# A change to a kernel

A Trainium2 kernel in raw Bass. Each change is traced through the code before it is run; then its result is given, and at the end why.

## The inputs

From the reference program:

~~~python
kernel_name = 'mk_prb_d1_jaxref_r4_e9b5a7'
_drawn_inputs = setup_inputs
def setup_inputs(seed: int=0):
    np.random.seed(seed)
    _w = jnp.asarray
    def _L0_attn_setup():
        import jax, jax.numpy as jnp
        import numpy as np
        D_MODEL = 256
        N_HEAD = 16
        SEQ = 512
        BATCH = 2
        key = jax.random.key(seed)
        x = jax.random.normal(key, (BATCH, SEQ, D_MODEL), dtype=jnp.float32)
        return {'x': x}
    _L0_attn_in = _L0_attn_setup()
    def _L0_ffn_setup():
        import jax, jax.numpy as jnp
        import numpy as np
        LORA_DIM = 16
        LORA_TOKEN_INDEX = 1
        B, S, D, H = (4, 512, 256, 1024)
        key = jax.random.key(seed)
        ks = jax.random.split(key, 6)
        x = jax.random.normal(ks[0], (B, S, D), dtype=jnp.float32)
        W1 = jax.random.normal(ks[1], (H, D), dtype=jnp.float32) * 0.02
        b1 = jnp.zeros((H,), dtype=jnp.float32)
        W2 = jax.random.normal(ks[2], (D, H), dtype=jnp.float32) * 0.02
        b2 = jnp.zeros((D,), dtype=jnp.float32)
        scale = jnp.asarray(0.001, dtype=jnp.float32)
        return {'x': x, 'W1': W1, 'b1': b1, 'W2': W2, 'b2': b2, 'scale': scale}
    _L0_ffn_in = _L0_ffn_setup()
    _d = {'L0_attn_x': _L0_attn_in['x'], 'L0_ffn_W1': _L0_ffn_in['W1'], 'L0_ffn_b1': _L0_ffn_in['b1'], 'L0_ffn_W2': _L0_ffn_in['W2'], 'L0_ffn_b2': _L0_ffn_in['b2'], 'L0_ffn_scale': _L0_ffn_in['scale']}
    _x0 = _d['L0_attn_x']
    _d['L0_attn_x'] = jax.random.normal(jax.random.fold_in(jax.random.key(seed), 1), (8, 1024, 256), dtype=_x0.dtype)
    del _x0
    return _d
def setup_inputs(seed=0):
    import zlib
    import numpy as np
    out = dict(_drawn_inputs(seed))
    spreads = {'L0_ffn_b1': (0.0, 0.313), 'L0_ffn_b2': (0.0, 0.1)}
    factors = {}
    for name, (base, spread) in spreads.items():
        noise = np.random.default_rng([zlib.crc32(name.encode()), seed]).standard_normal(out[name].shape)
        drawn = base * np.exp(spread * noise) if base else spread * noise
        out[name] = jnp.asarray(drawn.astype(out[name].dtype))
    for name, factor in factors.items():
        out[name] = (out[name] * factor).astype(out[name].dtype)
    return out
~~~

## The kernel

This version passes the check below.

~~~python
from contextlib import ExitStack
import concourse.bass as bass
from concourse import mybir
FP32 = mybir.dt.float32
FP32R = mybir.dt.float32r
FP16 = mybir.dt.float16
I32 = mybir.dt.int32
ALU = mybir.AluOpType
ACT = mybir.ActivationFunctionType
B, S, D, HID = 8, 1024, 256, 1024
P = 128
HEADS, HD = 16, 16
NT = S // P
DT = D // P
MT = HID // P
BANK = 512
GH = 4
GROUPS = HEADS // GH
VW = 32
QSCALE = 1024.0
EXP_SCALE = HD ** -0.5 / QSCALE ** 2
EPS = 1e-5
CHUNK = 512
TB = CHUNK // P
NLORA = 4
HEAD_ROWS = 4 * HD
SLOTS = [
    [(0, 0, 512)],
    [(1, 128, 384), (3, 384, 128)],
    [(0, 512, 512)],
    [(2, 256, 256), (6, 768, 256)],
    [(1, 512, 512)],
    [(4, 512, 512)],
    [(2, 512, 512)],
    [(5, 640, 384), (7, 896, 128)],
    [(3, 512, 512)],
]
NS = len(SLOTS)
HALF_DONE = (3, NS - 1)
SEQ = NS * GROUPS
ALL = B * SEQ
RING = 3
assert all(sum(n for _, _, n in segs) == BANK for segs in SLOTS)
assert sum(n for segs in SLOTS for _, _, n in segs) == sum(S - P * kb for kb in range(NT))
def columns(i):
    at = 0
    for kb, q0, n in SLOTS[i]:
        yield kb, q0, n, at, q0 == kb * P
        at += n
DIAG = [sum(c[4] for c in columns(i)) for i in range(NS)]
def masks_before(slot):
    return 2 * (slot // NS * sum(DIAG) + sum(DIAG[:slot % NS]))
PAIRS = SEQ // 2
BEHIND = {
    0: [("ffn1", 0, 0, 1)],
    1: [("ffn1", 0, 1, 2)],
    2: [("ffn1", 0, 2, MT)],
    3: [("ffn2", 0, 0, 8)],
    4: [("ffn2", 0, 8, 16)],
    5: [("ffn2", 0, 16, 24)],
    6: [("ffn2", 0, 24, 32)],
    7: [("ffn2", 0, 32, 40)],
    8: [("ffn2", 0, 40, 48)],
    9: [("ffn1", 1, 0, 1)],
    10: [("ffn1", 1, 1, 2)],
    11: [("ffn1", 1, 2, MT)],
    12: [("ffn2", 1, 0, 8)],
    13: [("ffn2", 1, 8, 16)],
    14: [("ffn2", 1, 16, 24)],
    15: [("ffn2", 1, 24, 32)],
    16: [("ffn2", 1, 32, 40)],
    17: [("ffn2", 1, 40, 48)],
}
FIRST_AHEAD = [("ffn1", 0, 0, 1)]
FIRST_BEHIND = {
    **BEHIND,
    0: [("ffn1", 0, 1, MT)],
    1: [("ffn2", 0, 0, 6)],
    2: [("ffn2", 0, 6, 12)],
    3: [("ffn2", 0, 12, 18)],
    4: [("ffn2", 0, 18, 24)],
    5: [("ffn2", 0, 24, 30)],
    6: [("ffn2", 0, 30, 36)],
    7: [("ffn2", 0, 36, 42)],
    8: [("ffn2", 0, 42, 48)],
}
def bursts(b):
    return (2, 11) if b else (0, 11)
HALF_PASSES = 3 * MT
FFN2_PASSES = DT * HALF_PASSES
HROWS = P // 2
LN_STATS, LN_RSTD, LN_APPLY, TURN_XN, SPLIT_PAIR, ADD_B2 = 2, 3, (3, 4), (4, 6), (10, 10), (7, 7)
SCALE_ODD, ADD_M1, SPLIT_XT, SPLIT_M1, ADD_M2, COPY_V, SPLIT_M2 = 9, 9, 11, 13, 15, 16, (17, 0)
FIRST_B2 = 4
PIECES = 4
XT_USES = 4
EARLY = (4, 4)
GELUS = 4
def early_before(b, c):
    return sum(EARLY) * b + sum(EARLY[:c])
def ahead(b, p):
    return FIRST_AHEAD if (b, p) == (0, 0) else ()
def behind(b, p):
    return (BEHIND if b else FIRST_BEHIND).get(p, ())
def heads_of(g):
    return slice(2 * GH * (g // 2) + g % 2, 2 * GH * (g // 2 + 1), 2)
def _uses():
    had, end = [0, 0], {}
    for b in range(B):
        for p in range(PAIRS):
            for what, c, first, until in (*ahead(b, p), *behind(b, p)):
                if what == "ffn1":
                    for m in range(first, until):
                        end[what, b, c, m] = m % 2, had[m % 2], len(end)
                        had[m % 2] += 1
                elif until == FFN2_PASSES:
                    end[what, b, c] = None, tuple(had), len(end)
                    had = [n + 1 for n in had]
    return end
USE = _uses()
assert len(USE) == B * (2 * MT + 2)
STACK_DMAS = 2 + GH
STORE_DMAS = 3
QUARTERS = P // VW
OUT_DMAS = QUARTERS * DT * 2
def attention_ffn(nc, x, w1t, w2t, b1, b2, scale, out):
    ctx = ExitStack()
    with ctx:
        def sb(name, shape, dt=FP32):
            return ctx.enter_context(nc.sbuf_tensor(name, shape, dt))
        def pb(name, shape):
            return ctx.enter_context(nc.psum_tensor(name, shape, FP32))
        def sem(name):
            return ctx.enter_context(nc.semaphore(name))
        k_dram = nc.dram_tensor("k_dram", [B, HEADS, HD, 2, S], FP16, kind="Internal").ap()
        q_dram = nc.dram_tensor("q_dram", [B, HEADS, HD, 2, 2, S], FP16, kind="Internal").ap()
        xt_dram = nc.dram_tensor("xt_dram", [B, 2, P, NT // 2, DT, QUARTERS, VW], FP32, kind="Internal").ap()
        even_dram = nc.dram_tensor("even_dram", [B, 2 * NLORA, D], FP32, kind="Internal").ap()
        q_stack = sb("q_stack", [P, 2, 2, S], FP16)
        k_stack = sb("k_stack", [P, 2, 2, S], FP16)
        probs = sb("probs", [P, RING, GH, BANK])
        v_ones = sb("v_ones", [P, NT, HEADS, VW])
        xn = sb("xn", [P, NT, D])
        xt_w2 = sb("xt_w2", [P, DT * S])
        xt = xt_w2[:, :].rearrange("p (t s) -> p t s", t=DT)
        w2 = xt_w2[:, :].rearrange("p (t o) -> p t o", t=MT)
        w1 = sb("w1", [P, DT, HID])
        xt_hi = sb("xt_hi", [P, DT, S], FP32R)
        xt_lo = sb("xt_lo", [P, DT, S], FP32R)
        xt_pair = sb("xt_pair", [P, 2, DT, S], FP16)
        w1_hi = sb("w1_hi", [P, DT, HID], FP32R)
        w1_lo = sb("w1_lo", [P, DT, HID], FP32R)
        w2_hi = sb("w2_hi", [P, MT, D], FP32R)
        w2_lo = sb("w2_lo", [P, MT, D], FP32R)
        xn_turned = sb("xn_turned", [P, NT // 2, DT, QUARTERS, VW])
        gelu = sb("gelu", [P, GELUS, CHUNK])
        g_hi = sb("g_hi", [P, MT, CHUNK], FP32R)
        g_lo = sb("g_lo", [P, MT, CHUNK], FP32R)
        even = sb("even", [P, 2 * NLORA, D])
        odd = sb("odd", [P, DT, 2 * NLORA])
        acc = sb("acc", [P, 2, DT, S // VW, VW])
        o_sb = sb("o_sb", [P, BANK])
        rden = sb("rden", [P, BANK // VW, 1])
        stats = sb("stats", [P, NT, 6])
        mean_var = sb("mean_var", [P, NT, 2])
        var_eps = sb("var_eps", [P, NT, 1])
        rstd = sb("rstd", [P, NT, 1])
        newton = sb("newton", [P, NT, 1])
        ident = xn_turned[:, 0, 0, :, :].rearrange("p k r -> p (k r)")
        b1_sb = sb("b1_sb", [P, MT])
        b2_sb = sb("b2_sb", [P, DT, VW])
        scale_sb = sb("scale_sb", [P, 1])
        scores = pb("scores", [P, 2, 2 * BANK])
        o_ps = pb("o_ps", [P, 2, BANK])
        work = pb("work", [P, 2, BANK])
        consts_in, b1_in = sem("consts_in"), sem("b1_in")
        ident_zero, ident_made, v_ones_made = sem("ident_zero"), sem("ident_made"), sem("v_ones_made")
        x_in = [sem(f"x_in{i}") for i in range(4)]
        acc_in = [sem("acc_in0"), sem("acc_in1")]
        w1_in, w2_in = sem("w1_in"), sem("w2_in")
        turned, turned_out = sem("turned"), sem("turned_out")
        xt_in = [sem("xt_in0"), sem("xt_in1")]
        stacks_in = [sem("stacks_in0"), sem("stacks_in1")]
        even_out, even_in, out_stored = sem("even_out"), sem("even_in"), sem("out_stored")
        xn_half_ready = sem("xn_half_ready")
        first_t, first_hi, first_lo = sem("first_t"), sem("first_hi"), sem("first_lo")
        first_xt_hi, first_xt_lo = sem("first_xt_hi"), sem("first_xt_lo")
        first_w1 = sem("first_w1")
        first_rows, first_even = sem("first_rows"), sem("first_even")
        first_stacks = sem("first_stacks")
        sel_zero, sel_made, spread = sem("sel_zero"), sem("sel_made"), sem("spread")
        pair_out = [sem(f"pair_out{t}") for t in range(DT)]
        scores_ready, exp_done, masked, pv_done = sem("scores_ready"), sem("exp_done"), sem("masked"), sem("pv_done")
        o_evac = [sem("o_evac0"), sem("o_evac1")]
        work_ready = sem("work_ready")
        work_free = [sem("work_free0"), sem("work_free1")]
        g_split, m2_added, gelu_early = sem("g_split"), sem("m2_added"), sem("gelu_early")
        w1_ready, w2_ready = sem("w1_ready"), sem("w2_ready")
        xn_ready, pair_ready, xt_split, v_ready = sem("xn_ready"), sem("pair_ready"), sem("xt_split"), sem("v_ready")
        o_added, ffn_added, w2_half_free = sem("o_added"), sem("ffn_added"), sem("w2_half_free")
        chain = sem("chain")
        block = ctx.enter_context(nc.Block())
        sel = q_stack[:, 1, :, :].rearrange("p u s -> p (u s)")[:, 0:8 * P].rearrange("p (k u a m) -> p k u a m", k=2, u=2, a=2)
        first_bank = [work[:, 0, :], work[:, 1, :], o_ps[:, 0, :], o_ps[:, 1, :]]
        def x_quarter(eng, b, i):
            blocks = slice(NT // 4 * i, NT // 4 * (i + 1))
            eng.dma_start(xn[:, blocks, :], x[b, :, :].rearrange("(t p) d -> p t d", p=P)[:, blocks, :])\
               .then_inc(x_in[i], 16)
        def acc_quarter(eng, b, j):
            eng.dma_start(acc[VW * j:VW * (j + 1), b % 2, :, :, :],
                          x[b, :, :].rearrange("(a r) (t j c) -> j r t a c", r=VW, t=DT, j=QUARTERS)[j]).then_inc(acc_in[b % 2], 16)
        def out_quarter(eng, b, half, t, j):
            rows = slice(BANK // VW * half, BANK // VW * (half + 1))
            eng.dma_start(out[b, :, :].rearrange("(a r) (t j c) -> j r t a c", r=VW, t=DT, j=QUARTERS)[j, :, t, rows, :],
                          acc[VW * j:VW * (j + 1), b % 2, t, rows, :]).then_inc(out_stored, 16)
        def q_part(eng, b, t, part):
            heads = slice(HEADS // DT * t, HEADS // DT * (t + 1))
            eng.dma_start(q_dram[b, heads, :, :, part, :].rearrange("h c a s -> (h c) a s"),
                          xt_pair[:, part, t, :].unsqueeze(1).broadcast_to([P, 2, S])).then_inc(pair_out[t], 16)
        def stacks_half(eng, b, g, h, tok=slice(0, S)):
            rows = slice(HEAD_ROWS * h, HEAD_ROWS * (h + 1))
            n = tok.stop - tok.start
            eng.dma_start(q_stack[rows, g % 2, :, tok],
                          q_dram[b, heads_of(g), :, :, :, tok].rearrange("(u h) c a e s -> h (c a e) u s", h=2)[h])\
               .then_inc(stacks_in[g % 2], 16)
            for u in range(GH // 2):
                eng.dma_start(k_stack[rows, g % 2, u, tok],
                              k_dram[b, heads_of(g), :, :, tok].rearrange("(u h) c a s -> u h (c a) s", h=2)[u, h]
                              .unsqueeze(1).broadcast_to([2 * HD, 2, n])).then_inc(stacks_in[g % 2], 16)
        @block.sync
        def _(sp):
            def load_x(b):
                for i in range(4):
                    x_quarter(sp, b, i)
            def load_acc(b):
                for j in range(QUARTERS):
                    acc_quarter(sp, b, j)
            def store_acc(b, half, t):
                sp.wait_ge(o_added, 2 * (GROUPS * b + 2 * t + 1) + half + 1)
                sp.wait_ge(ffn_added, 2 * DT * b + DT * half + t + 1)
                for j in range(QUARTERS // 2 if (b, half, t) == (B - 1, 1, 1) else QUARTERS):
                    out_quarter(sp, b, half, t, j)
            def load_w1():
                sp.dma_start(w1[:, :, :], w1t.rearrange("(t p) h -> p t h", p=P)).then_inc(w1_in, 16)
            def load_w2():
                sp.dma_start(w2, w2t.rearrange("(t p) o -> p t o", p=P)).then_inc(w2_in, 16)
            def store_even(b):
                sp.dma_start(even_dram[b, :, :], xn[1:1 + 4 * NLORA:2, 0, :]).then_inc(even_out, 16)
            def load_even(b):
                sp.wait_ge(even_out, 16 * b)
                sp.dma_start(even[:, :, :], even_dram[b, :, :].partition_broadcast(P)).then_inc(even_in, 16)
            def store_k(b, t):
                heads = slice(HEADS // DT * t, HEADS // DT * (t + 1))
                sp.wait_ge(pair_ready, DT * b + t + 1)
                sp.dma_start(k_dram[b, heads, :, :, :].rearrange("h c a s -> (h c) a s"),
                             xt_pair[:, :, t, :]).then_inc(pair_out[t], 16)
            def store_heads(b, t):
                store_k(b, t)
                for part in range(2):
                    q_part(sp, b, t, part)
            def load_stacks(b, g):
                sp.wait_ge(pair_out[g // 2], 16 * STORE_DMAS * (b + 1))
                for h in range(2):
                    stacks_half(sp, b, g, h)
            def store_turned(b, half):
                sp.wait_ge(turned, 2 * (b - 1) + half + 1)
                sp.dma_start(xt_dram[b, half, :, :, :, :, :].rearrange("p n t k r -> p (n t k r)"),
                             xn_turned[:, :, :, :, :].rearrange("p n t k r -> p (n t k r)")).then_inc(turned_out, 16)
            def load_xt(b, half):
                sp.wait_ge(turned_out, 16 * (2 * (b - 1) + half + 1))
                for t in range(DT):
                    for k in range(QUARTERS):
                        sp.dma_start(xt[VW * k:VW * (k + 1), t, BANK * half:BANK * (half + 1)],
                                     xt_dram[b, half, :, :, t, k, :].rearrange("(i c) n r -> c n i r", i=QUARTERS))\
                          .then_inc(xt_in[half], 16)
            def scored(slots):
                sp.wait_ge(scores_ready, 2 * slots)
            x_quarter(sp, 0, 0)
            x_quarter(sp, 0, 2)
            load_w1()
            load_w2()
            store_k(0, 0)
            q_part(sp, 0, 0, 0)
            sp.wait_ge(pair_out[0], 16 * STORE_DMAS)
            for h in range(2):
                stacks_half(sp, 0, 0, h, slice(BANK, S))
            store_heads(0, 1)
            sp.wait_ge(first_stacks, 2)
            load_stacks(0, 1)
            load_acc(0)
            for b in range(B):
                more = b + 1 < B
                if more:
                    sp.wait_ge(v_ready, GROUPS * (b + 1))
                    if b == 0:
                        sp.wait_ge(first_rows, 2)
                    load_x(b + 1)
                    if b:
                        sp.wait_ge(w1_ready, b)
                    else:
                        sp.wait_ge(first_w1, NLORA)
                    load_w1()
                if b:
                    store_acc(b - 1, 1, 0)
                    store_acc(b - 1, 1, 1)
                scored(SEQ * b + NS)
                load_stacks(b, 2)
                if more:
                    if b:
                        sp.wait_ge(out_stored, 16 * OUT_DMAS * b)
                    load_acc(b + 1)
                    sp.wait_ge(xn_ready, b + 2)
                    store_even(b + 1)
                    store_turned(b + 1, 0)
                    sp.wait_ge(m2_added, b + 1)
                    load_even(b + 1)
                if more:
                    store_turned(b + 1, 1)
                    sp.wait_ge(w2_ready, 2 * b + 2)
                    load_xt(b + 1, 0)
                    load_xt(b + 1, 1)
                scored(SEQ * b + 2 * NS)
                load_stacks(b, 3)
                store_acc(b, 0, 0)
                if more:
                    store_heads(b + 1, 0)
                    store_heads(b + 1, 1)
                    sp.wait_ge(xt_split, b + 1)
                    load_w2()
                    scored(SEQ * b + 3 * NS)
                    load_stacks(b + 1, 0)
                store_acc(b, 0, 1)
                if more:
                    scored(SEQ * (b + 1))
                    load_stacks(b + 1, 1)
            store_acc(B - 1, 1, 0)
            store_acc(B - 1, 1, 1)
            sp.wait_ge(out_stored, 16 * OUT_DMAS * B)
        @block.gpsimd
        def _(pool):
            pool.memset(ident, 0.0).then_inc(ident_zero, 1)
            pool.memset(v_ones[:, :, :, HD:HD + 1], 1.0)
            pool.memset(v_ones[:, :, :, HD + 1:VW], 0.0).then_inc(v_ones_made, 1)
            pool.wait_ge(ident_zero, 1)
            pool.affine_select(out=ident, in_=ident, compare_op=ALU.not_equal, fill=1.0, base=0,
                               pattern=[[-1, P]], channel_multiplier=1).then_inc(ident_made, 1)
            pool.memset(sel, 0.0).then_inc(sel_zero, 1)
            pool.wait_ge(sel_zero, 1)
            pool.wait_ge(ident_made, 1)
            for k in range(2):
                for u in range(GH // 2):
                    one = ident[:, HEAD_ROWS * u:HEAD_ROWS * (u + 1)].rearrange("p (h g c) -> p h g c", h=2, g=2)[:, :, 0, :]
                    for part in range(2):
                        rows = sel[:, k, u, part, :].rearrange("p (h c a e) -> p h c a e", h=2, c=HD, a=2)
                        rows = rows[:, :, :, :, part] if k else rows[:, :, :, part, :]
                        ins = pool.tensor_copy(rows, one.unsqueeze(3).broadcast_to([P, 2, HD, 2]))
            ins.then_inc(sel_made, 1)
            pool.wait_ge(xn_ready, 1)
            for g in range(GROUPS):
                pool.tensor_copy(v_ones[:, :, heads_of(g), 0:HD],
                                 xn[:, :, :].rearrange("p t (h d) -> p t h d", h=HEADS)[:, :, heads_of(g), :])\
                    .then_inc(v_ready, 1)
            for slot in range(ALL):
                if not DIAG[slot % NS]:
                    continue
                for half in range(2):
                    pool.wait_ge(exp_done, 2 * slot + half + 1)
                    for _, _, _, at, diagonal in columns(slot % NS):
                        if diagonal:
                            blk = probs[:, slot % RING, 2 * half:2 * half + 2, at:at + P]
                            pool.affine_select(out=blk, in_=blk, compare_op=ALU.is_ge, fill=0.0, base=0,
                                               pattern=[[0, 2], [1, P]], channel_multiplier=-1).then_inc(masked, 1)
        @block.scalar
        def _(act):
            def exps(slot):
                for half in range(2):
                    act.wait_ge(scores_ready, 2 * slot + half + 1)
                    act.activation(probs[:, slot % RING, 2 * half:2 * half + 2, :].rearrange("p h q -> p (h q)"),
                                   scores[:, half, :], ACT.Exp, scale=EXP_SCALE).then_inc(exp_done, 1)
            def copy_even(half):
                act.wait_ge(first_rows, half + 1)
                act.copy(even[:, NLORA * half:NLORA * (half + 1), :].rearrange("p i d -> p (i d)"),
                         work[:, :, :].rearrange("p a n -> p (a n)"))\
                   .then_inc(first_even, 1)
            def gelus(b, c):
                for m in range(MT):
                    bank, had, end = USE["ffn1", b, c, m]
                    done = MT * (2 * b + c) + m
                    if m < EARLY[c]:
                        act.wait_ge(work_free[bank], had + 1)
                        act.activation(gelu[:, m % GELUS, :], gelu[:, m % GELUS, :], ACT.Gelu,
                                       bias=b1_sb[:, m:m + 1]).then_inc(gelu_early, 1)
                        continue
                    act.wait_ge(work_ready, end + 1)
                    act.wait_ge(g_split, done + 1 - GELUS)
                    act.activation(gelu[:, m % GELUS, :], work[:, bank, :], ACT.Gelu,
                                   bias=b1_sb[:, m:m + 1]).then_inc(work_free[bank], 1)
            x_quarter(act, 0, 1)
            x_quarter(act, 0, 3)
            act.dma_start(scale_sb[:, :], scale.partition_broadcast(P)).then_inc(consts_in, 16)
            act.dma_start(b1_sb[:, :], b1).then_inc(b1_in, 16)
            for j in range(QUARTERS):
                act.dma_start(b2_sb[VW * j:VW * (j + 1), :, :],
                              b2.rearrange("(t j c) -> j t c", t=DT, j=QUARTERS)[j].partition_broadcast(VW))\
                   .then_inc(consts_in, 16)
            for u in range(XT_USES):
                act.wait_ge(first_t, u + 1)
                act.activation(xt_pair[:, 0, u // 2, BANK * (u % 2):BANK * (u % 2 + 1)], first_bank[u], ACT.Copy,
                               scale=QSCALE).then_inc(first_hi, 1)
            act.wait_ge(pair_ready, 1)
            q_part(act, 0, 0, 1)
            def high_xt(u):
                act.wait_ge(first_lo, u + 1)
                act.copy(xt_hi[:, u // 2, BANK * (u % 2):BANK * (u % 2 + 1)], first_bank[u]).then_inc(first_xt_hi, 1)
            for u in range(2):
                high_xt(u)
            act.wait_ge(spread, 1)
            act.copy(k_stack[:, 0, :, 0:BANK], scores[:, 0, :].rearrange("p (u s) -> p u s", u=2)).then_inc(first_stacks, 1)
            for u in range(2, XT_USES):
                high_xt(u)
            copy_even(0)
            exps(0)
            copy_even(1)
            exps(1)
            act.wait_ge(b1_in, 16)
            for b in range(B):
                for p in range(PAIRS):
                    slot = SEQ * b + 2 * p
                    for ahead in (slot + 2, slot + 3):
                        if ahead < ALL:
                            exps(ahead)
                    if p in bursts(b):
                        gelus(b, bursts(b).index(p))
            act.wait_ge(o_added, 2 * GROUPS * B)
            act.wait_ge(ffn_added, 2 * DT * B)
            for j in range(QUARTERS // 2, QUARTERS):
                out_quarter(act, B - 1, 1, 1, j)
        @block.tensor
        def _(pe):
            def bank_for(*piece):
                bank, had, _ = USE[piece]
                if had:
                    pe.wait_ge(work_free[bank], had)
                return bank
            def scores_of(slot):
                b, g, i = slot // SEQ, slot // NS % GROUPS, slot % NS
                if slot == 0:
                    pe.wait_ge(first_stacks, 2)
                elif slot == 2:
                    pe.wait_ge(stacks_in[0], 16 * STACK_DMAS)
                elif i == 0:
                    pe.wait_ge(stacks_in[g % 2], 16 * STACK_DMAS * (2 * b + g // 2 + 1))
                for half in range(2):
                    if 2 * slot + half >= 2:
                        pe.wait_ge(exp_done, 2 * slot + half - 1)
                    for kb, q0, n, at, _ in columns(i):
                        for h in range(2):
                            rows = slice(HEAD_ROWS * h, HEAD_ROWS * (h + 1))
                            last = pe.matmul(scores[:, half, h * BANK + at:h * BANK + at + n],
                                             k_stack[rows, g % 2, half, kb * P:(kb + 1) * P],
                                             q_stack[rows, g % 2, half, q0:q0 + n], start=at == 0, stop=True,
                                             skip_group_check=True)
                    last.then_inc(scores_ready, 1)
            def times_v(slot):
                b, g, i = slot // SEQ, slot // NS % GROUPS, slot % NS
                if i == 0:
                    pe.wait_ge(v_ready, GROUPS * b + g + 1)
                pe.wait_ge(exp_done, 2 * slot + 2)
                masks = masks_before(slot) + DIAG[i]
                for kb, q0, n, at, diagonal in columns(i):
                    half = q0 // BANK
                    if diagonal:
                        masks += 1
                        pe.wait_ge(masked, masks)
                    if kb == 0 and slot >= NS:
                        pe.wait_ge(o_evac[half], GROUPS * b + g)
                    for j in range(GH):
                        last = pe.matmul(o_ps[VW * j:VW * (j + 1), half, q0 % BANK:q0 % BANK + n],
                                         v_ones[:, kb, heads_of(g).start + 2 * j, :], probs[:, slot % RING, j, at:at + n],
                                         start=kb == 0, stop=True, skip_group_check=True)
                last.then_inc(pv_done, 1)
            def ffn1(b, c, first, until):
                tok = slice(CHUNK * c, CHUNK * (c + 1))
                if c == 0 and first == 0:
                    if b:
                        pe.wait_ge(w1_ready, b)
                        pe.wait_ge(xt_split, b)
                    else:
                        pe.wait_ge(first_xt_lo, 3)
                        pe.wait_ge(first_even, 2)
                for m in range(first, until):
                    if b == 0 and c == 0 and m % 2 == 0:
                        pe.wait_ge(first_w1, m // 2 + 1)
                    hid = slice(P * m, P * (m + 1))
                    bank = bank_for("ffn1", b, c, m)
                    passes = [(w, xx, t) for t in range(DT) for w, xx in ((w1_hi, xt_hi), (w1_hi, xt_lo), (w1_lo, xt_hi))]
                    for n, (w, xx, t) in enumerate(passes):
                        last = pe.matmul(work[:, bank, :], w[:, t, hid], xx[:, t, tok],
                                         start=n == 0, stop=n == len(passes) - 1)
                    last.then_inc(work_ready, 1)
            def ffn2(b, c, first, until):
                if first == 0:
                    pe.wait_ge(w2_ready, 2 * b + 1)
                    for bank, had in enumerate(USE["ffn2", b, c][1]):
                        pe.wait_ge(work_free[bank], had)
                passes = [(gg, w, m) for m in range(MT) for gg, w in ((g_hi, w2_hi), (g_lo, w2_hi), (g_hi, w2_lo))]
                for n in range(first, until):
                    turned_round, at = divmod(n, HALF_PASSES)
                    gg, w, m = passes[at]
                    if not turned_round and at % 3 == 0:
                        pe.wait_ge(g_split, MT * (2 * b + c) + m + 1)
                    if n == HALF_PASSES // 2:
                        pe.wait_ge(w2_ready, 2 * b + 2)
                    for h in (1, 0) if turned_round else (0, 1):
                        t = h ^ turned_round
                        rows = slice(HROWS * h, HROWS * (h + 1))
                        last = pe.matmul(work[:, t, :], w[rows, m, P * t:P * (t + 1)], gg[rows, m, :],
                                         start=n == 0, stop=n == FFN2_PASSES - 1, skip_group_check=True)
                    if (c, n) == (1, HALF_PASSES + HALF_PASSES // 2 - 1):
                        last.then_inc(w2_half_free, 1)
                if until == FFN2_PASSES:
                    last.then_inc(work_ready, 1)
            pe.wait_ge(ident_made, 1)
            for u in range(XT_USES):
                pe.wait_ge(xn_half_ready if u == 0 else xn_ready, 1)
                for t in range(BANK // P):
                    last = pe.transpose(first_bank[u][:, P * t:P * (t + 1)],
                                        xn[:, 4 * (u % 2) + t, P * (u // 2):P * (u // 2 + 1)], ident)
                last.then_inc(first_t, 1)
            pe.wait_ge(sel_made, 1)
            pe.wait_ge(first_lo, 1)
            for k in range(2):
                for u in range(GH // 2):
                    for part in range(2):
                        last = pe.matmul(scores[:, k, BANK * u:BANK * (u + 1)], sel[:, k, u, part, :],
                                         xt_pair[:, part, 0, 0:BANK], start=part == 0, stop=part == 1)
                last.then_inc(spread, 1)
            def spread_even(half):
                for i in range(NLORA):
                    row = 2 * (NLORA * half + i) + 1
                    last = pe.matmul(work[:, i // 2, D * (i % 2):D * (i % 2 + 1)],
                                     ident[:, row:row + 1].broadcast_to([P, P]), xn[:, 0, :], start=i % 2 == 0, stop=True,
                                     skip_group_check=True)
                last.then_inc(first_rows, 1)
            pe.wait_ge(first_xt_lo, 2)
            spread_even(0)
            scores_of(0)
            pe.wait_ge(first_even, 1)
            spread_even(1)
            scores_of(1)
            for b in range(B):
                for p in range(PAIRS):
                    slot = SEQ * b + 2 * p
                    for _, *arg in ahead(b, p):
                        ffn1(b, *arg)
                    if slot + 2 < ALL:
                        scores_of(slot + 2)
                    end = (b, p) == (B - 1, PAIRS - 1)
                    if slot == 0:
                        pe.wait_ge(first_xt_lo, XT_USES)
                    if not end:
                        times_v(slot)
                        times_v(slot + 1)
                    if slot + 3 < ALL:
                        scores_of(slot + 3)
                    for what, *arg in behind(b, p):
                        if what == "ffn1":
                            ffn1(b, *arg)
                        else:
                            ffn2(b, *arg)
                    if end:
                        times_v(slot)
                        times_v(slot + 1)
        @block.vector
        def _(dve):
            links = [0]
            def link(ins):
                links[0] += 1
                ins.then_inc(chain, 1)
                dve.wait_ge(chain, links[0])
            def ln_stats(b):
                for t in range(NT):
                    if t % (NT // 4) == 0:
                        dve.wait_ge(x_in[t // (NT // 4)], 16 * b + 16)
                    ins = dve.bn_stats(stats[:, t, :], xn[:, t, :])
                link(ins)
                for t in range(NT):
                    ins = dve.bn_aggr(mean_var[:, t, :], stats[:, t, :])
                link(ins)
            def ln_rstd():
                link(dve.tensor_scalar(var_eps[:, :, :], mean_var[:, :, 1:2], EPS, None, ALU.add))
                link(dve.tensor_scalar(newton[:, :, :].bitcast(I32), var_eps[:, :, :].bitcast(I32), 1, None,
                                       ALU.logical_shift_right))
                link(dve.tensor_scalar(rstd[:, :, :].bitcast(I32), newton[:, :, :].bitcast(I32), -1.0,
                                       float(0x5F3759DF), ALU.mult, ALU.add))
                for _ in range(3):
                    link(dve.scalar_tensor_tensor(newton[:, :, :], rstd[:, :, :], -0.5, rstd[:, :, :], ALU.mult, ALU.mult))
                    link(dve.tensor_tensor(newton[:, :, :], newton[:, :, :], var_eps[:, :, :], ALU.mult))
                    link(dve.scalar_tensor_tensor(rstd[:, :, :], newton[:, :, :], 1.5, rstd[:, :, :], ALU.add, ALU.mult))
            def ln_apply(half, done):
                for t in range(NT // 2 * half, NT // 2 * (half + 1)):
                    ins = dve.tensor_scalar(xn[:, t, :], xn[:, t, :], mean_var[:, t, 0:1], rstd[:, t, :],
                                            ALU.subtract, ALU.mult)
                if done is not None:
                    ins.then_inc(done, 1)
            def evacuated(*piece):
                bank, had, _ = USE[piece]
                dve.wait_ge(work_free[bank], had + 1)
            def turn_xn(half):
                for n in range(2):
                    blocks = slice(2 * n, 2 * n + 2)
                    ins = dve.transpose(xn_turned[:, blocks, :, :, :].rearrange("p n t k r -> p (n t k r)"),
                                        xn[:, NT // 2 * half + 2 * n:NT // 2 * half + 2 * n + 2, :]
                                        .rearrange("p n d -> p (n d)"))
                ins.then_inc(turned, 1)
            def split_pair(b, t):
                for half in range(2):
                    dve.wait_ge(xt_in[half], 16 * DT * QUARTERS * b)
                dve.wait_ge(pair_out[t], 16 * STORE_DMAS * b)
                link(dve.tensor_scalar(xt_pair[:, 0, t, :], xt[:, t, :], QSCALE, None, ALU.mult))
                dve.scalar_tensor_tensor(xt_pair[:, 1, t, :], xt[:, t, :], QSCALE, xt_pair[:, 0, t, :],
                                         ALU.mult, ALU.subtract).then_inc(pair_ready, 1)
            def split(hi, lo, full, done):
                link(dve.tensor_copy(hi, full))
                dve.tensor_tensor(lo, full, hi.bitcast(FP32), ALU.subtract).then_inc(done, 1)
            def scale_odd(b):
                dve.wait_ge(xt_in[0], 16 * DT * QUARTERS * b)
                rows = xt[:, :, 2:2 + 4 * NLORA:2]
                link(dve.tensor_scalar(odd[:, :, :], rows, scale_sb[:, 0:1], None, ALU.mult))
            def split_pieces(hi, lo, full, done, count=PIECES):
                n = hi.shape[1] // count
                pieces = [slice(n * i, n * (i + 1)) for i in range(count)]
                for cols in pieces:
                    ins = dve.tensor_copy(hi[:, cols], full[:, cols])
                link(ins)
                for cols in pieces:
                    ins = dve.tensor_tensor(lo[:, cols], full[:, cols], hi[:, cols].bitcast(FP32), ALU.subtract)
                ins.then_inc(done, 1)
            def split_xt():
                split_pieces(xt_hi[:, :, :].rearrange("p t s -> p (t s)"), xt_lo[:, :, :].rearrange("p t s -> p (t s)"),
                             xt_w2[:, :], xt_split)
            def copy_v(g):
                dve.tensor_copy(v_ones[:, :, heads_of(g), 0:HD],
                                xn[:, :, :].rearrange("p t (h d) -> p t h d", h=HEADS)[:, :, heads_of(g), :])\
                   .then_inc(v_ready, 1)
            def add_m1(b):
                dve.wait_ge(w1_in, 16 * b + 16)
                dve.wait_ge(even_in, 16 * b)
                for t in range(DT):
                    for i in range(NLORA):
                        part = w1[:, t, D * i:D * (i + 1)]
                        ins = dve.scalar_tensor_tensor(part, even[:, i, :], odd[:, t, i:i + 1], part, ALU.mult, ALU.add)
                link(ins)
            def split_m1():
                split_pieces(w1_hi[:, :, :].rearrange("p t h -> p (t h)"), w1_lo[:, :, :].rearrange("p t h -> p (t h)"),
                             w1[:, :, :].rearrange("p t h -> p (t h)"), w1_ready)
            def add_m2(b, rows=slice(0, HID // D)):
                dve.wait_ge(w2_in, 16 * b + 16)
                if b == 0:
                    dve.wait_ge(first_even, 2)
                step = HID // D
                cols = D // NLORA
                w2_v = w2.rearrange("p (c t) o -> p c t o", t=DT)
                for t in range(DT):
                    for i in range(NLORA):
                        part = w2_v[:, rows, t, cols * i:cols * (i + 1)]
                        ins = dve.scalar_tensor_tensor(
                            part, even[:, NLORA + i, :].rearrange("p (a c) -> p c a", c=step)[:, rows, :],
                            odd[:, t, NLORA + i:NLORA + i + 1], part, ALU.mult, ALU.add)
                if rows.stop < step:
                    link(ins)
                else:
                    ins.then_inc(m2_added, 1)
                    dve.wait_ge(m2_added, b + 1)
            def split_m2(half):
                rows = slice(MT // 2 * half, MT // 2 * (half + 1))
                split_pieces(w2_hi[:, rows, :].rearrange("p t o -> p (t o)"), w2_lo[:, rows, :].rearrange("p t o -> p (t o)"),
                             w2[:, rows, :].rearrange("p t o -> p (t o)"), w2_ready, PIECES // 2)
            def add_b2(b, t):
                dve.wait_ge(acc_in[b % 2], 16 * QUARTERS * (b // 2 + 1))
                part = acc[:, b % 2, t, :, :]
                link(dve.tensor_tensor(part, part, b2_sb[:, t, :].unsqueeze(1).broadcast_to([P, S // VW, VW]), ALU.add))
            def evac_o(slot):
                b, g, half = slot // SEQ, slot // NS % GROUPS, HALF_DONE.index(slot % NS)
                dve.wait_ge(pv_done, slot + 1)
                dve.transpose(o_sb[:, :], o_ps[:, half, :]).then_inc(o_evac[half], 1)
                dve.wait_ge(o_evac[half], slot // NS + 1)
                o_t = o_sb[:, :].rearrange("p (a c) -> p a c", c=VW)
                link(dve.reciprocal(rden[:, :, :], o_t[:, :, HD:HD + 1]))
                link(dve.tensor_tensor(o_t[:, :, 0:HD], o_t[:, :, 0:HD],
                                       rden[:, :, :].broadcast_to([P, BANK // VW, HD]), ALU.mult))
                part = acc[:, b % 2, g // 2, BANK // VW * half:BANK // VW * (half + 1), HD * (g % 2):HD * (g % 2 + 1)]
                dve.tensor_tensor(part, part, o_t[:, :, 0:HD], ALU.add).then_inc(o_added, 1)
                dve.wait_ge(o_added, 2 * (slot // NS) + half + 1)
            def add_ffn(b, c):
                _, had, end = USE["ffn2", b, c]
                dve.wait_ge(work_ready, end + 1)
                for t in range(DT):
                    dve.transpose(o_sb[:, :], work[:, t, :]).then_inc(work_free[t], 1)
                    dve.wait_ge(work_free[t], had[t] + 1)
                    part = acc[:, b % 2, t, CHUNK // VW * c:CHUNK // VW * (c + 1), :]
                    dve.tensor_tensor(part, part, o_sb[:, :].rearrange("p (a c) -> p a c", c=VW), ALU.add)\
                       .then_inc(ffn_added, 1)
                    dve.wait_ge(ffn_added, 2 * DT * b + DT * c + t + 1)
            def copy_early(b, c, first, until):
                for m in range(first, min(until, EARLY[c])):
                    bank, _, end = USE["ffn1", b, c, m]
                    dve.wait_ge(work_ready, end + 1)
                    dve.tensor_copy(gelu[:, m % GELUS, :], work[:, bank, :]).then_inc(work_free[bank], 1)
            def split_gelu(b, c, first=0, until=MT):
                for m in range(first, until):
                    if m < EARLY[c]:
                        dve.wait_ge(gelu_early, early_before(b, c) + m + 1)
                    else:
                        evacuated("ffn1", b, c, m)
                    split(g_hi[:, m, :], g_lo[:, m, :], gelu[:, m % GELUS, :], g_split)
            dve.wait_ge(v_ones_made, 1)
            ln_stats(0)
            ln_rstd()
            ln_apply(0, xn_half_ready)
            ln_apply(1, xn_ready)
            for u in range(XT_USES):
                tok = slice(BANK * (u % 2), BANK * (u % 2 + 1))
                dve.wait_ge(first_hi, u + 1)
                ins = dve.scalar_tensor_tensor(xt_pair[:, 1, u // 2, tok], first_bank[u], QSCALE,
                                               xt_pair[:, 0, u // 2, tok], ALU.mult, ALU.subtract)
                ins.then_inc(first_lo, 1)
                if u % 2:
                    dve.wait_ge(first_lo, u + 1)
                    dve.sem_inc(pair_ready, 1)
            dve.wait_ge(consts_in, 16 * (1 + QUARTERS))
            def low_xt(u):
                tok = slice(BANK * (u % 2), BANK * (u % 2 + 1))
                dve.wait_ge(first_xt_hi, u + 1)
                if u % 2 == 0:
                    link(dve.tensor_scalar(odd[:, u // 2, :], first_bank[u][:, 2:2 + 4 * NLORA:2], scale_sb[:, 0:1], None, ALU.mult))
                dve.tensor_tensor(xt_lo[:, u // 2, tok], first_bank[u], xt_hi[:, u // 2, tok].bitcast(FP32), ALU.subtract)\
                   .then_inc(first_xt_lo, 1)
            for u in range(2):
                low_xt(u)
            dve.wait_ge(spread, 2)
            dve.tensor_copy(q_stack[:, 0, :, 0:BANK], scores[:, 1, :].rearrange("p (u s) -> p u s", u=2))\
               .then_inc(first_stacks, 1)
            for u in range(2, XT_USES):
                low_xt(u)
            def first_w1_quarter(i):
                cols = slice(D * i, D * (i + 1))
                for t in range(DT):
                    ins = dve.scalar_tensor_tensor(w1[:, t, cols], even[:, i, :], odd[:, t, i:i + 1], w1[:, t, cols],
                                                   ALU.mult, ALU.add)
                link(ins)
                split(w1_hi[:, :, cols], w1_lo[:, :, cols], w1[:, :, cols], first_w1)
            def first_burst():
                half = MT // 2
                low, high = (xx[:, 0:half, :].rearrange("p t o -> p (t o)") for xx in (w2_lo, w2_hi))
                full = w2[:, 0:half, :].rearrange("p t o -> p (t o)")
                add_m2(0, slice(0, 2))
                copy_early(0, 0, 1, 2)
                link(dve.tensor_copy(high, full))
                for m in range(2, EARLY[0]):
                    copy_early(0, 0, m, m + 1)
                split_gelu(0, 0, 0, half)
                dve.tensor_tensor(low, full, high.bitcast(FP32), ALU.subtract).then_inc(w2_ready, 1)
                split_gelu(0, 0, half, MT)
                add_m2(0, slice(2, 4))
                split_m2(1)
            dve.wait_ge(w1_in, 16)
            dve.wait_ge(first_even, 1)
            for i in range(NLORA - 1):
                first_w1_quarter(i)
            copy_early(0, 0, 0, 1)
            first_w1_quarter(NLORA - 1)
            first_burst()
            for b in range(B):
                more = b + 1 < B
                for p in range(PAIRS):
                    slot = SEQ * b + 2 * p
                    end = (b, p) == (B - 1, PAIRS - 1)
                    def evac_slots():
                        for s in (slot, slot + 1):
                            if s % NS in HALF_DONE:
                                evac_o(s)
                    if p == SPLIT_M2[0] and more:
                        dve.wait_ge(w2_half_free, b + 1)
                        split_m2(0)
                    if b == 0 and p == 1:
                        dve.wait_ge(acc_in[0], 16 * QUARTERS)
                    if b == 0 and p == FIRST_B2:
                        for t in range(DT):
                            add_b2(0, t)
                    if p not in bursts(b) and not end:
                        evac_slots()
                    if p == SPLIT_M2[1] and b:
                        split_m2(1)
                    for what, *arg in behind(b, p):
                        if what == "ffn1" and (b or p):
                            copy_early(b, *arg)
                            if arg[2] == MT:
                                split_gelu(b, arg[0])
                        elif what == "ffn2" and arg[2] == FFN2_PASSES:
                            add_ffn(b, arg[0])
                    if p in bursts(b) or end:
                        evac_slots()
                    if more:
                        if p == LN_STATS:
                            ln_stats(b + 1)
                        if p == LN_RSTD:
                            ln_rstd()
                        if p == LN_APPLY[0]:
                            ln_apply(0, None)
                        if p == LN_APPLY[1]:
                            ln_apply(1, xn_ready)
                            dve.wait_ge(xn_ready, b + 2)
                        for half in range(2):
                            if p == TURN_XN[half]:
                                if b or half:
                                    dve.wait_ge(turned_out, 16 * (2 * b + half))
                                turn_xn(half)
                        for t in range(DT):
                            if p == SPLIT_PAIR[t]:
                                split_pair(b + 1, t)
                        for t in range(DT):
                            if p == ADD_B2[t]:
                                add_b2(b + 1, t)
                        if p == SCALE_ODD:
                            scale_odd(b + 1)
                        if p == SPLIT_XT:
                            split_xt()
                        if p == COPY_V:
                            for g in range(GROUPS - 1):
                                copy_v(g)
                        if p == ADD_M1:
                            add_m1(b + 1)
                        if p == SPLIT_M1:
                            split_m1()
                        if p == PAIRS - 1:
                            copy_v(GROUPS - 1)
                        if p == ADD_M2:
                            add_m2(b + 1)
def kernel(**inputs):
    import numpy as np
    import concourse.bacc as bacc
    from concourse.bass_utils import run_bass_kernel_spmd
    nc = bacc.Bacc("TRN2", target_bir_lowering=False, num_devices=1)
    arrays = {
        "x": np.ascontiguousarray(inputs["L0_attn_x"]),
        "w1t": np.ascontiguousarray(np.transpose(inputs["L0_ffn_W1"])),
        "w2t": np.ascontiguousarray(np.transpose(inputs["L0_ffn_W2"])),
        "b1": np.ascontiguousarray(np.transpose(np.reshape(inputs["L0_ffn_b1"], (MT, P)))),
        "b2": np.reshape(inputs["L0_ffn_b2"], (D,)),
        "scale": np.reshape(inputs["L0_ffn_scale"], (1,)),
    }
    args = [nc.dram_tensor(n, a.shape, mybir.dt.from_np(a.dtype), kind="ExternalInput").ap() for n, a in arrays.items()]
    args.append(nc.dram_tensor("out", (B, S, D), FP32, kind="ExternalOutput").ap())
    attention_ffn(nc, *args)
    r = run_bass_kernel_spmd(nc, [arrays], core_ids=[0])
    return r.results[0]["out"]
~~~

## The check

Each version is built for the chip and then run in the instruction-level simulator with its race detector on. The run must end, and the outputs must be finite and agree with the reference within bounds. A version can fail by a data race, a semaphore race, a deadlock, NaN or inf, wrong values, a read of memory that it has not written, or a refusal by the build. The simulator fills memory that was never written with NaN and refuses most reads of bytes that still belong to an earlier tile. The race detector takes semaphore waits and drains, with what follows from them, as order. Queue order serves between TensorE's matmuls and transposes, except in the row-tile case below; on another engine it does not order a compute instruction's write after an earlier compute instruction's read, whatever the distance. It also counts as data races, when nothing orders them, two engines on one PSUM bank and 32-partition quadrant, reads included; two matmuls from different row tiles of one tiling mode into one bank and quadrant; and two Pool instructions in which different Q7 cores both read or both write the same 16 partitions, the cores being counted from each operand's start partition. A wait on an engine's compute instruction covers its earlier compute instructions. Most reads of SBUF or PSUM bytes last written under another tensor's name are refused, padding included.

## Change 1, to the kernel above

~~~diff
--- before.py
+++ after.py
@@ -53,20 +53,20 @@
 PAIRS = SEQ // 2
 BEHIND = {
     0: [("ffn1", 0, 0, 1)],
-    1: [("ffn1", 0, 1, 2)],
-    2: [("ffn1", 0, 2, MT)],
-    3: [("ffn2", 0, 0, 8)],
-    4: [("ffn2", 0, 8, 16)],
-    5: [("ffn2", 0, 16, 24)],
+    1: [("ffn1", 0, 1, MT)],
+    2: [("ffn2", 0, 0, 6)],
+    3: [("ffn2", 0, 6, 12)],
+    4: [("ffn2", 0, 12, 18)],
+    5: [("ffn2", 0, 18, 24)],
     6: [("ffn2", 0, 24, 32)],
     7: [("ffn2", 0, 32, 40)],
     8: [("ffn2", 0, 40, 48)],
     9: [("ffn1", 1, 0, 1)],
-    10: [("ffn1", 1, 1, 2)],
-    11: [("ffn1", 1, 2, MT)],
-    12: [("ffn2", 1, 0, 8)],
-    13: [("ffn2", 1, 8, 16)],
-    14: [("ffn2", 1, 16, 24)],
+    10: [("ffn1", 1, 1, MT)],
+    11: [("ffn2", 1, 0, 6)],
+    12: [("ffn2", 1, 6, 12)],
+    13: [("ffn2", 1, 12, 18)],
+    14: [("ffn2", 1, 18, 24)],
     15: [("ffn2", 1, 24, 32)],
     16: [("ffn2", 1, 32, 40)],
     17: [("ffn2", 1, 40, 48)],
@@ -85,7 +85,7 @@
     8: [("ffn2", 0, 42, 48)],
 }
 def bursts(b):
-    return (2, 11) if b else (0, 11)
+    return (1, 10) if b else (0, 10)
 HALF_PASSES = 3 * MT
 FFN2_PASSES = DT * HALF_PASSES
 HROWS = P // 2
~~~

### Trace

1. The diff, in order.
 - `BEHIND` 1 to 5: chunk 0's `ffn1` m=1..7 all move to pair 1. `ffn2` starts at pair 2 with 6 passes per pair up to n=24. This touches `work`, `gelu`, `g_hi`/`g_lo`, `work_ready`, `work_free`, `g_split`.
 - `BEHIND` 10 to 14: the same for chunk 1, with `ffn1` m=1..7 at pair 10 and `ffn2` at pairs 11 to 17.
 - `bursts`: (2, 11) becomes (1, 10) for b>=1, and (0, 11) becomes (0, 10) for b=0. This moves ACT's `gelus` and the pairs where DVE defers `evac_slots()`.

2. Coverage of the ranges. For b>=1, chunk 0 has `ffn1` 0-1, 1-8, then `ffn2` 0-6, 6-12, 12-18, 18-24, 24-32, 32-40, 40-48 at pairs 2..8. Chunk 1 repeats this at 9..17. Batch 0 overrides keys 0..8 and inherits 9..17. `_uses()` depends only on order, which is unchanged, so every `USE` entry keeps its value. Its length is 8*(16+2)=144, as asserted.

3. Do ACT's bursts match the pairs where PE issues m=1..7? b=0: PE at pair 0 (`FIRST_BEHIND`), ACT at 0. b>=1: both at 1. Chunk 1: both at 10 for every b. `bursts(b).index(p)` gives c=0 or 1. They match.

4. Can the burst at b=1, p=1 deadlock? Slot is 38.
 - ACT first runs `exps(40)` and `exps(41)`, then `gelus(1, 0)`.
 - PE runs `scores_of(40)`, `times_v(38)`, `times_v(39)`, `scores_of(41)`, then `ffn1` m=1..7. The scores wait only on exps that ACT issues before the gelus.
 - DVE runs `copy_early(1, 0, 1, 8)`, which takes m=1..3, and then `split_gelu`. m=0 was copied at p=0.
 - PE m=2 waits for bank 0's release by the copy of m=0, and m=3 for bank 1's by m=1. PE m=4 and m=5 wait for the copies of m=2 and m=3. All these are DVE copies that precede its first split.
 - ACT m=0..3 waits for those copies. DVE's split m=0 waits `gelu_early` at early_before+1, and early_before(1,0)=8 gives 9, which is ACT's ninth early gelu.
 - ACT m=4 waits `g_split` >= done+1-4 with done=16*1+4=20, so 17. That is split m=0 of batch 1 (16 earlier splits plus one). It then releases bank 0 for PE m=6. m=7 follows likewise.
 The chain descends in m and closes.

5. Same at p=10. DVE enters with pair 9's `scale_odd` and `add_m1` behind it. Those need `w1_in`, `even_in` and `xt_in[0]`; SP supplies `even_in` after `turned` and `m2_added` >= b+1, and `xt_in[0]` after these and `w2_ready` >= 2b+2. The last is made at p=0 of b, or in `first_burst` for b=0. None of them needs PE's pair 10. SP's `scored(SEQ * b + NS)` needs slot 8 of the batch, which PE scores by pair 3. No cycle.

6. `ffn2` now begins at pair 2. n=0 waits `w2_ready` 2b+1, made by `split_m2(0)` at p=17 of the previous batch. n=12, at p=4, waits 2b+2, made at p=0. `g_split` waits for m=0,1 in n=0..5 rest on the splits at DVE's pair 1. `w2_half_free` is at n=24+12-1=35 with c=1, inside [32,40) at pair 16, ahead of DVE's wait at pair 17. All satisfiable.

7. Does an earlier split overwrite `g_hi`/`g_lo` still being read? Chunk 1's splits at p=10 follow `add_ffn(b, 0)` at p=8, which waits `work_ready` for the last of chunk 0's passes. Chunk 0's splits at p=1 follow `add_ffn(b-1, 1)` at p=17. The order is a semaphore wait in both cases.

8. `xt_hi`/`xt_lo`: `split_xt` at p=11 overwrites what `ffn1(b, 1)` reads. Those reads now end in PE's pair 10, and DVE's pair-10 `evacuated` for m=7 follows ACT's gelu, which waited `work_ready`. `split_m1` at p=13 follows as well. The margin grew by a pair.

9. `gelu` buffers. The copies of m=1..3 overwrite slots last read by the previous chunk's splits. PE's `ffn2` waited on every one of those `g_split` values and DVE then waited on its `work_ready` in `add_ffn`. Reads are therefore ordered before the new writes by semaphores, not just by the queue.

10. Mixed writers of `work_free`. For bank 0, DVE increments for m=0,2 and ACT for m=4,6. PE issues m=4 only after the count covers m=2, and ACT waits `work_ready` of m=4. The increments are therefore totally ordered per bank, and `add_ffn` follows `work_ready` of `ffn2`. No ambiguous wait appears.

11. The deferred evacuations. At p=1 of b>=1 the slots are 2 and 3 of the batch. Slot 3 is in `HALF_DONE`, so `evac_o` for half 0 now comes after the gelu work. Can PE rewrite `o_ps[:, 0, :]` first? Slots 4..8 write: 1@512, 4@512, 2@512, 5@640 with 7@896, 3@512. All are half 1, bank 1 of the tensor. Half 0 is next written by slot 9 at pair 4, guarded by `o_evac[half]` >= 4b+1. PE's pair-1 burst needs no `o_evac` of this group; slot 2's kb=0 in half 1 needs 4b, made at p=17 of the previous batch.

12. At p=10 the slots are 20 and 21; 21%9=3, again half 0, deferred. Slots 22..26 write half 1, and slot 27 comes at pair 13. At p=11 slots 22, 23 have residues 4, 5, so nothing is evacuated there either way. At b=0, p=1 is no burst, so slot 3 is evacuated at the usual place, after its `acc_in[0]` wait.

13. `o_sb` and `acc`. Each `evac_o` ends with an `o_added` wait and each turn of the loop in `add_ffn` ends with a `ffn_added` wait. Moving evacuation past the splits keeps these chained. `acc_in` for b>=1 was waited on in `add_b2` at p=7 of the previous batch. SP's `store_acc(b, 0, 0)` needs `o_added` 8b+3, from slot 12, unaffected.

14. `split_pair` at p=10 runs after the longer burst. It feeds SP's `store_heads`, then `load_stacks(b + 1, 0)`. Group 3's stacks were already queued before that, so PE can reach pair 17 without it.

15. Probs ring: ACT's `exps(slot+3)` still waits scores that PE issues after `times_v(slot)`. Values of all products are the same passes in the same order, so numerics do not move.

16. Weighing: no fault was found. The riskiest new access is the deferred transpose of `o_ps` half 0 at pairs 1 and 10, closed by `pe.wait_ge(o_evac[half], GROUPS * b + g)` before kb=0 and by half 1 being the only bank used meanwhile. The forecast is a pass.

Verdict before the run: it passes the check (chance of passing: 94 in 100).

### Result

The version passed the check. It also gave the right result on a Trainium2 chip.

## Why change 1 passed

A near version failed with a data race:

~~~text
PsumBankConflict: PSUM bank conflict (core 0): PE WRITE(work) and the earlier PE WRITE(work) both use PSUM bank 6, partitions 0-31, and nothing orders them: the earlier instruction is PE instruction #603 and engine PE is only synchronized with PE instructions through #580. PSUM collision: two Tensor Engine matmuls from different row tiles (stationary operands at SBUF partitions 0 and 64, tiling mode 64x128) write the same PSUM bank quadrant (partitions 0-127 and 0-127) without ordering. The PE array runs different row tiles of one tiling mode concurrently; on trn2 this is NRT error 1004 (PSUM_COLLISION) at 4 or more fp32 columns per matmul and silently wrong sums at 1-2 columns.
[cut]
~~~

From that version to this one:

~~~diff
--- before.py
+++ after.py
@@ -56,19 +56,19 @@
     1: [("ffn1", 0, 1, MT)],
     2: [("ffn2", 0, 0, 6)],
-    3: [("ffn2", 0, 6, 13)],
-    4: [("ffn2", 0, 13, 20)],
-    5: [("ffn2", 0, 20, 27)],
-    6: [("ffn2", 0, 27, 34)],
-    7: [("ffn2", 0, 34, 41)],
-    8: [("ffn2", 0, 41, 48)],
+    3: [("ffn2", 0, 6, 12)],
+    4: [("ffn2", 0, 12, 18)],
+    5: [("ffn2", 0, 18, 24)],
+    6: [("ffn2", 0, 24, 32)],
+    7: [("ffn2", 0, 32, 40)],
+    8: [("ffn2", 0, 40, 48)],
     9: [("ffn1", 1, 0, 1)],
     10: [("ffn1", 1, 1, MT)],
     11: [("ffn2", 1, 0, 6)],
-    12: [("ffn2", 1, 6, 13)],
-    13: [("ffn2", 1, 13, 20)],
-    14: [("ffn2", 1, 20, 27)],
-    15: [("ffn2", 1, 27, 34)],
-    16: [("ffn2", 1, 34, 41)],
-    17: [("ffn2", 1, 41, 48)],
+    12: [("ffn2", 1, 6, 12)],
+    13: [("ffn2", 1, 12, 18)],
+    14: [("ffn2", 1, 18, 24)],
+    15: [("ffn2", 1, 24, 32)],
+    16: [("ffn2", 1, 32, 40)],
+    17: [("ffn2", 1, 40, 48)],
 }
 FIRST_AHEAD = [("ffn1", 0, 0, 1)]
~~~

The fragile place is the turn inside `ffn2` at n=24. With `t = h ^ turned_round`, n=23 writes `work[:, 0, :]` from rows 0-63, and n=24 writes that same bank first from rows 64-127. The ranges keep `("ffn2", 0, 18, 24)` and `("ffn2", 0, 24, 32)` in different pairs, and chunk 1 and `FIRST_BEHIND` also cut at 24.

Between them PE runs `scores_of(slot + 2)`, `times_v` and `scores_of(slot + 3)`. The last waits `exp_done` at 2*(slot+3)-1 = 2*(slot+2)+1, the first exp of slot+2. That exp waits for a `scores_ready` increment made after n=23. By the check's rule that a wait on an engine's compute instruction covers its earlier compute instructions, n=23 is ordered before n=24.

The near version put 24 inside `("ffn2", 0, 20, 27)` and `("ffn2", 1, 20, 27)`. No wait stands between n=23 and n=24 there, since `g_split` is waited on only in round 0. The message gives bank 6, which is `work[:, 0, :]` after four banks of `scores` and two of `o_ps`, and stationary partitions 0 and 64. It names no pass; n=23 against n=24 is the likely pair, probably first in batch 0's pair 14. The rule is in the message, and the Trainium skill's PSUM page has it too.

The trace in hindsight. The forecast was right. Nothing in it decided this case, though: step 2 listed the ranges and step 6 walked n=0, 12 and 35, but none looked at n=24, where the row halves exchange banks. The row-tile rule never appears, so the pass was reached without closing the main risk. Step 16 called the `o_ps` evacuation riskiest; its guard, `o_evac[half]` at 4b+1 for slot 9, recounts correctly. The result bears out the absence of deadlock argued in steps 4 to 6 and the buffer orders of steps 7 to 11. No step rested on left-out lines.

To carry over. When passes that alternate row tiles are divided anew between other work, find the pass where the tiles exchange PSUM banks, and check that a semaphore wait covering the last pass before it still falls between the two.
